# A change to a kernel

A Trainium2 kernel in raw Bass. Each change is traced through the code before it is run; then its result is given, and at the end why.

## The reference

~~~python
import numpy as np
import jax
import jax.numpy as jnp
def _softmax(x, axis=-1):
    return jax.nn.softmax(x, axis=axis)
def _gelu(x):
    return jax.nn.gelu(x, approximate=True)
def _silu(x):
    return jax.nn.silu(x)
def _sigmoid(x):
    return jax.nn.sigmoid(x)
def _layernorm(x, axis=-1, eps=1e-05):
    m = jnp.mean(x, axis=axis, keepdims=True)
    v = jnp.var(x, axis=axis, keepdims=True)
    return (x - m) / jnp.sqrt(v + eps)
def _scatter_add(tgt, idx, src, axis=0):
    return tgt.at[idx].add(src)
def _segment_sum(src, seg, n):
    return jax.ops.segment_sum(src, seg, n)
kernel_name = 'mk_adj_preln_d1_adj_r2_c8da03'
def setup_inputs(seed: int=0):
    np.random.seed(seed)
    _w = jnp.asarray
    def _rec_inputs():
        import jax
        import jax.numpy as jnp
        _gk = jax.random.key(seed)
        x = -0.006082 + 1.001 * jax.random.normal(jax.random.fold_in(_gk, 1), (8192, 64), jnp.float32)
        _a = jax.random.bernoulli(jax.random.fold_in(_gk, 2), 0.000488281, (8192, 8192))
        adj = _a.astype(jnp.int32)
        return (x, adj)
    x, adj = _rec_inputs()
    def _L0_gnn_setup():
        import jax, jax.numpy as jnp
        import numpy as np
        ALPHA = 0.2
        NEG_INF = -9000000000000000.0
        key = jax.random.key(seed)
        k1, k2, k3, k4 = jax.random.split(key, 4)
        N, F_IN, F_OUT = (512, 64, 64)
        h = jax.random.normal(k1, (N, F_IN), dtype=jnp.float32)
        adj = jax.random.randint(k2, (N, N), 0, 2, dtype=jnp.int32)
        lim_W = 1.414 * np.sqrt(6.0 / (F_IN + F_OUT))
        W = jax.random.uniform(k3, (F_IN, F_OUT), minval=-lim_W, maxval=lim_W, dtype=jnp.float32)
        lim_a = 1.414 * np.sqrt(6.0 / (2 * F_OUT + 1))
        a = jax.random.uniform(k4, (2 * F_OUT, 1), minval=-lim_a, maxval=lim_a, dtype=jnp.float32)
        return {'h': h, 'adj': adj, 'W': W, 'a': a}
    _L0_gnn_all = _L0_gnn_setup()
    _L0_gnn_in = {k: v for k, v in _L0_gnn_all.items() if k in ('W', 'a')}
    del _L0_gnn_all
    return {'x': x, 'adj': adj, 'L0_gnn_W': _L0_gnn_in['W'], 'L0_gnn_a': _L0_gnn_in['a']}
def reference(x, adj, L0_gnn_W, L0_gnn_a):
    import jax
    import jax.numpy as jnp
    def _L0_gnn_ref(h, adj, W, a):
        import jax, jax.numpy as jnp
        import numpy as np
        ALPHA = 0.2
        NEG_INF = -9000000000000000.0
        F_OUT = W.shape[1]
        Wh = h @ W
        a1, a2 = (a[:F_OUT, 0], a[F_OUT:, 0])
        e = (Wh @ a1)[:, None] + (Wh @ a2)[None, :]
        e = jax.nn.leaky_relu(e, negative_slope=ALPHA)
        scores = jnp.where(adj > 0, e, jnp.float32(NEG_INF))
        attention = jax.nn.softmax(scores, axis=1)
        h_prime = attention @ Wh
        return jax.nn.elu(h_prime)
    h = jnp.maximum(_layernorm(x, axis=-1), 0.0)
    x = x + _L0_gnn_ref(h, adj, L0_gnn_W, L0_gnn_a)
    return x
_drawn_inputs = setup_inputs
def setup_inputs(seed=0):
    import zlib
    import numpy as np
    out = dict(_drawn_inputs(seed))
    spreads = {}
    factors = {}
    for name, (base, spread) in spreads.items():
        noise = np.random.default_rng([zlib.crc32(name.encode()), seed]).standard_normal(out[name].shape)
        drawn = base * np.exp(spread * noise) if base else spread * noise
        out[name] = jnp.asarray(drawn.astype(out[name].dtype))
    for name, factor in factors.items():
        out[name] = (out[name] * factor).astype(out[name].dtype)
    return out
~~~

## The kernel

This version passes the check below. Parts that the changes do not touch are left out, as marked.

~~~python
from contextlib import ExitStack
import concourse.bass as bass
from concourse import mybir
ALU = mybir.AluOpType
ACT = mybir.ActivationFunctionType
AX = mybir.AxisListType
F32 = mybir.dt.float32
BF16 = mybir.dt.bfloat16
F16 = mybir.dt.float16
I32 = mybir.dt.int32
P = 128
ALPHA = 0.2
EPS = 1e-5
BIG = 2.0 ** 40
TOP = 2.0 ** 15
LEAST = 2.0 ** -14
SPLIT = 2.0 ** 11
MASKED = -4.5e16
def build_gat(nc, x, adj, W, a, out, s_nodes):
    N, F = x.shape
    FE = F + 1
# ... lines 22 to 44 stand in the diff
            return ctx.enter_context(nc.sbuf_tensor(name, shape, dt))
        def sem(name):
            return ctx.enter_context(nc.semaphore(name))
        adj_ring = sb("adj_ring", [P, RC, K, CJ], I32)
        san = sb("san", [P, RC, K, CJ], BF16)
        srow = sb("srow", [P, N])
        Wh = sb("Wh", [P, JB, FX])
        V = sb("V", [P, JB, 3 * FP], F16)
        rings = sb("rings", [P, 2 * RU + BU, WU], BF16)
        mask = rings[:, 0:RU]
        up = rings[:, RU:2 * RU]
        step = rings[:, 2 * RU:2 * RU + BU]
        flat = rings[:, :, :].rearrange("p r w -> p (r w)").bitcast(F32)
        xh = flat[:, 0:JB * F].rearrange("p (r f) -> p r f", f=F)
        sq = san[:, :, :, :].rearrange("p s k j -> p (s k j)").bitcast(F32).rearrange("p (r f) -> p r f", f=F)
        hT = V[:, :, :].rearrange("p j v -> p (j v)")[:, 0:2 * (JB // 2) * P].bitcast(F32)
# ... lines 61 to 67 stand in the diff
        Wx = sb("Wx", [P, 2 * FX])
        a_sb = sb("a_sb", [F, 2])
        eps = sb("eps", [P, 1])
        stat = sb("stat", [P, 5, JB])
# ... lines 72 to 76 left out
        uu = sb("uu", [P, 4, JB])
        nt = sb("nt", [P, JB])
        bt = sb("bt", [P, JB])
        yy = sb("yy", [P, JB, 2])
# ... lines 81 to 105 stand in the diff
        s_x = [sem(f"x_loaded_{b}") for b in range(NR)]
        s_w = sem("weights_loaded")
        s_id0 = sem("identity_cleared")
# ... lines 109 to 136 left out
        s_small = sem("small_columns_ready")
        s_yy = sem("exponents_ready")
        s_ab = sem("alpha_beta_ready")
        s_umin = sem("umin_ready")
        s_flag = sem("flag_ready")
        s_ab4 = sem("alpha_beta_of_low_parts_ready")
        s_Y = [sem(f"Y_{h}_ready") for h in range(2)]
        s_hi = [sem(f"high_{h}_ready") for h in range(2)]
        s_lo = [sem(f"low_{h}_ready") for h in range(2)]
        s_V = sem("V_negated")
        s_tree = sem("tree_step")
        s_adj = [sem(f"adj_loaded_{s}") for s in range(RC)]
        s_san = [sem(f"chunk_sanitized_{s}") for s in range(RC)]
        s_T = [sem(f"unit_transposed_{u}") for u in range(BU)]
        s_mask = sem("masks_written")
        s_stepA = sem("steps_written_by_ScalarE")
        s_stepV = sem("steps_written_by_VectorE")
# ... lines 154 to 162 stand in the diff
        s_neg = sem("negative_part_ready")
        s_exp = sem("exp_ready")
        s_res = sem("result_ready")
        s_out = sem("out_stored")
# ... lines 167 to 174 stand in the diff
            @block.sync
            def _(sp):
                xs = x.rearrange("(r p) f -> p r f", p=P)
                with nc.allow_non_contiguous_dma(reason="rows of x, 256 bytes each"):
                    for b in range(NR):
                        sp.dma_start(xh[:, b * RR:(b + 1) * RR, :], xs[:, b * RR:(b + 1) * RR, :])\
                            .then_inc(s_x[b], 16)
                def load(g, q):
                    for s in range(RC):
                        sp.wait_ge(s_san[s], ONE + g * QG + q)
                        sp.dma_start(adj_ring[:, s], adj_v[g, :, :, bass.ds((q * RC + s) * CJ, CJ)])\
                            .then_inc(s_adj[s], 16)
                load(0, 0)
                sp.wait_ge(s_sT, 1)
                sp.dma_start(s_nodes.rearrange("(j p) -> j p", p=P), sT[:, :]).then_inc(s_snode, 16)
                sp.wait_ge(s_snode, 16)
                for c, done in ((slice(0, WI), s_srow0), (slice(WI, N), s_srow)):
                    sp.dma_start(srow[:, c], s_nodes[c].partition_broadcast(P)).then_inc(done, 16)
                with sp.Fori(1, QG) as q:
                    load(0, q)
# ... lines 195 to 200 stand in the diff
                nc.gpsimd.memset(ident[:, :], 0.0).then_inc(s_id0, 1)
                nc.gpsimd.memset(identb[:, :], 0.0).then_inc(s_id0, 1)
                nc.gpsimd.memset(ones[:, :], 1.0).then_inc(s_const, 1)
                nc.gpsimd.memset(zerob[:, :], 0.0).then_inc(s_const, 1)
                nc.gpsimd.memset(Wx[:, :], 0.0).then_inc(s_const, 1)
                nc.gpsimd.memset(eps[:, :], EPS).then_inc(s_const, 1)
                nc.gpsimd.memset(tot[:, F:FE], float(N)).then_inc(s_const, 1)
                nc.gpsimd.memset(ext[:, 2:3], 0.0).then_inc(s_const, 1)
                pool.wait_ge(s_id0, 2)
                for m in (ident, identb):
                    nc.gpsimd.affine_select(out=m[:, :], in_=m[:, :], compare_op=ALU.not_equal, fill=1.0, base=0,
                                            pattern=[[-1, P]], channel_multiplier=1).then_inc(s_const, 1)
                pool.wait_ge(s_const, 8)
                pool.wait_ge(s_w, 48)
# ... lines 215 to 253 stand in the diff
                    nc.gpsimd.tensor_tensor(sums[:, :, :], parts[:, :, 0], parts[:, :, 1], ALU.add).then_inc(s_fix, 1)
# ... lines 255 to 286 stand in the diff
                    act.dma_start(a_sb[:, :], a.rearrange("(c f) o -> f (c o)", c=2)).then_inc(s_w, 16)
                def squares(b):
                    r = slice(b * RR, (b + 1) * RR)
                    act.wait_ge(s_xc, b + 1)
                    nc.scalar.activation(sq[:, r], xh[:, r], ACT.Square).then_inc(s_sq, 1)
                def copy_hT(b):
                    act.wait_ge(s_hT, b + 1)
                    nc.scalar.activation(hT[:, b * PR * P:(b + 1) * PR * P].rearrange("p (b w) -> p b w", b=2),
                                         hT_ps[b % 2], ACT.Relu).then_inc(s_hTc, 1)
                def deviation(b):
                    r = slice(b * RR, (b + 1) * RR)
                    act.wait_ge(s_var, b + 1)
                    nc.scalar.activation(stat[:, 3, r], stat[:, 2, r], ACT.Sqrt, bias=eps[:, :],
                                         scale=1.0 / F).then_inc(s_std, 1)
                act.wait_ge(s_wp, 1)
                nc.scalar.activation(WT[:, :], psum[0:F, 7, 0:P], ACT.Copy).then_inc(s_wt, 1)
# ... lines 303 to 305 left out
                nc.scalar.activation(Wx[0:F, F:FX], psum[0:F, 7, P:P + 2], ACT.Copy).then_inc(s_wx, 1)
                nc.scalar.activation(Wx[F:P, FX + F:2 * FX], psum[F:P, 7, P:P + 2], ACT.Copy).then_inc(s_wx, 1)
# ... lines 308 to 313 left out
                deviation(NR - 1)
                act.wait_ge(s_norm, 2)
                nc.scalar.activation(ext[0:F, 2:3], norm2[:, :], ACT.Sqrt, scale=float(F)).then_inc(s_sq2, 1)
                act.wait_ge(s_sTp, 1)
                nc.scalar.activation(sT[:, :], psum[0:JB, 1, 0:P], ACT.Copy).then_inc(s_sT, 1)
                act.wait_ge(s_lim, 1)
                t_all = Wh[:, :, F + 1]
                nc.scalar.activation(uu[:, 0], t_all, ACT.Exp, bias=lim[:, 3:4]).then_inc(s_u, 1)
# ... lines 322 to 382 stand in the diff
                    dve.wait_ge(s_x[b], 16)
                    nc.vector.reduce_sum(stat[:, 0, r], xh[:, r], axis=AX.X).then_inc(s_sum, 1)
                    dve.wait_ge(s_sum, b + 1)
                    nc.vector.tensor_scalar(stat[:, 1, r], stat[:, 0, r], -1.0 / F, None, ALU.mult).then_inc(s_nm, 1)
                    dve.wait_ge(s_nm, b + 1)
                    nc.vector.tensor_tensor(xh[:, r], xh[:, r], stat[:, 1, r].unsqueeze(2).to_broadcast([P, RR, F]),
                                            ALU.add).then_inc(s_xc, 1)
                def variance(b):
                    r = slice(b * RR, (b + 1) * RR)
                    dve.wait_ge(s_sq, b + 1)
                    nc.vector.reduce_sum(stat[:, 2, r], sq[:, r], axis=AX.X).then_inc(s_var, 1)
                def copy_Wh(b):
                    r = slice(b * RR, (b + 1) * RR)
                    dve.wait_ge(s_std, b + 1)
                    nc.vector.reciprocal(stat[:, 4, r], stat[:, 3, r]).then_inc(s_rstd, 1)
# ... lines 398 to 421 left out
                dve.wait_ge(s_Whc, 2 * NR)
# ... lines 423 to 426 left out
                nc.vector.tensor_scalar(ext[:, 1:2], ext[:, 1:2], -1.0, None, ALU.mult).then_inc(s_ext, 1)
                dve.wait_ge(s_extp, 1)
                nc.vector.tensor_reduce(ext2[:, 0:1], psum[0:3, 0, 0:P], AX.X, ALU.max).then_inc(s_ext, 1)
                dve.wait_ge(s_ext, 4)
                nc.vector.tensor_scalar(extd[:, :], ident[0:3, 0:3], ext2[:, 0:1], None, ALU.mult).then_inc(s_ext, 1)
                dve.wait_ge(s_extp, 2)
                nc.vector.tensor_copy(lim[:, 0:3], psum[:, 0, P:P + 3]).then_inc(s_ext, 1)
                dve.wait_ge(s_ext, 6)
                nc.vector.tensor_scalar(lim[:, 3:4], lim[:, 0:1], -1.0, None, ALU.mult)
                nc.vector.tensor_scalar(lim[:, 4:5], lim[:, 0:1], -ALPHA, None, ALU.mult)
                nc.vector.tensor_scalar(lim[:, 5:6], lim[:, 2:3], 1.0, 1.0 / (TOP * SPLIT), ALU.max, ALU.mult).then_inc(s_lim, 1)
                dve.wait_ge(s_lim, 1)
                nc.vector.reciprocal(lim[:, 6:7], lim[:, 5:6]).then_inc(s_lim, 1)
                dve.wait_ge(s_u, 2)
# ... lines 441 to 457 stand in the diff
                                            ALU.mult).then_inc(s_V, 1)
                s_all = Wh[:, :, F]
                nc.vector.tensor_scalar(yy[:, :, 0], s_all, lim[:, 0:1], 1 - ALPHA, ALU.add, ALU.mult).then_inc(s_yy, 1)
                dve.wait_ge(s_yy, 1)
                nc.vector.tensor_scalar(yy[:, :, 1], yy[:, :, 0], -1.0, 0.0, ALU.mult, ALU.min).then_inc(s_ext, 1)
                dve.wait_ge(s_ext, 7)
                nc.vector.tensor_scalar(yy[:, :, 0], yy[:, :, 0], 0.0, None, ALU.min).then_inc(s_yy, 1)
                nc.vector.tensor_scalar(nt[:, :], Wh[:, :, F + 1], -1.0, None, ALU.mult).then_inc(s_ext, 1)
                low_parts(0)
                dve.wait_ge(s_umin, 1)
                nc.vector.tensor_scalar(flag[:, :], umin[:, :], lim[:, 6:7], LEAST * SPLIT, ALU.mult, ALU.is_lt)\
                    .then_inc(s_flag, 1)
                dve.wait_ge(s_srow0, 16)
# ... lines 471 to 513 stand in the diff
                    pe.sem_inc(v, ONE)
                pe.wait_ge(s_w, 48)
                pe.wait_ge(s_const, 8)
                nc.tensor.transpose(psum[0:F, 7, 0:P], W2[:, :], ident[:, :]).then_inc(s_wp, 1)
                pe.wait_ge(s_wt, 1)
                nc.tensor.matmul(psum[:, 7, P:P + 2], WT[:, :], a_sb[:, :], start=True, stop=True).then_inc(s_wp, 1)
                def transpose_round(b):
# ... lines 521 to 523 left out
                    for c in range(PR):
                        r = 2 * (b * PR + c)
                        last = nc.tensor.transpose(hT_ps[b % 2][:, c // 4, (c % 4) * P:(c % 4 + 1) * P],
                                                   xh[:, r:r + 2, :].rearrange("p r f -> p (r f)"), ident[:, :])
                    last.then_inc(s_hT, 1)
                def Wh_half_rounds(b):
                    pe.wait_ge(s_hTc, b + 1)
                    for i in range(2):
                        if b:
                            pe.wait_ge(s_Whc, 2 * b + i - 1)
                        for c in range(HP):
                            last = nc.tensor.matmul(Wh_ps[i][:, c // (HP // 2), (c % (HP // 2)) * 2 * FX:
                                                             (c % (HP // 2) + 1) * 2 * FX],
                                                    pair(b * PR + i * HP + c), Wx[:, :], start=True, stop=True)
                        last.then_inc(s_Wh, 1)
# ... lines 539 to 544 left out
                pe.wait_ge(s_Whc, 2 * NR)
                nc.tensor.transpose(psum[0:JB, 1, 0:P], Wh[:, :, F], ident[:, :]).then_inc(s_sTp, 1)
                pe.wait_ge(s_ext, 3)
                pe.wait_ge(s_sq2, 1)
                nc.tensor.transpose(psum[0:3, 0, 0:P], ext[:, :], ident[:, :]).then_inc(s_extp, 1)
                pe.wait_ge(s_ext, 5)
                nc.tensor.matmul(psum[:, 0, P:P + 3], ones[0:3, :], extd[:, :], start=True, stop=True).then_inc(s_extp, 1)
                def transpose_unit(m, u):
# ... lines 553 to 577 stand in the diff
                        if u + LEAD < BU:
                            transpose_unit(m, u + LEAD)
                        elif not last:
# ... lines 581 to 593 stand in the diff
                for u in range(LEAD):
                    transpose_unit(0, u)
                with pe.Fori(0, G - 1) as g:
                    open_group(g)
                    with pe.Fori(0, QG) as q:
                        body(g * QG + q, q)
                    close_group()
                open_group(G - 1)
                with pe.Fori(0, QG - 1) as q:
# ... lines 603 to 635 left out
        with nc.Block() as general:
# ... lines 637 to 646 left out
            def _(act):
                with act.If(needed(act)):
# ... lines 649 to 651 left out
                    with act.Fori(0, JB) as i:
                        act.wait_ge(g_dve, i * DSTEPS + 6)
                        for r in range(NR):
                            nc.scalar.activation(score[:, r * Q:(r + 1) * Q], score[:, r * Q:(r + 1) * Q], ACT.Exp,
                                                 bias=rowmax).then_inc(g_prob, 1)
# ... lines 657 to 665 left out
            def _(dve):
                with dve.If(needed(dve)):
# ... lines 668 to 676 left out
                    with dve.Fori(0, JB) as i:
                        def after(k):
                            dve.wait_ge(g_dve, i * DSTEPS + k)
# ... lines 680 to 713 left out
            def _(pe):
                with pe.If(needed(pe)):
                    for r in range(NR):
                        if r >= 2:
                            pe.wait_ge(g_even if r % 2 == 0 else g_odd, r // 2)
                        for j in range(RR):
                            jb = r * RR + j
                            last = nc.tensor.transpose(half[r % 2][:, j // 4, (j % 4) * P:(j % 4 + 1) * P],
# ... lines 722 to 725 left out
                    with pe.Fori(0, JB) as i:
                        pe.wait_ge(g_res, ONE + i)
                        for r in range(NR):
# ... lines 729 to 731 left out
                            for j in range(RR):
                                jb = r * RR + j
                                last = nc.tensor.transpose(half[r % 2][:, j // 4, (j % 4) * P:(j % 4 + 1) * P],
# ... lines 735 to 738 left out
                        for jb in range(JB):
                            last = nc.tensor.matmul(acc1, probT[:, jb * P:(jb + 1) * P], Wh1[:, jb, :],
# ... lines 741 to 758 left out
~~~

## The check

Each version is built for the chip and then run in the instruction-level simulator with its race detector on. The run must end, and the outputs must be finite and agree with the reference within bounds. A version can fail by a data race, a semaphore race, a deadlock, NaN or inf, wrong values, a read of memory that it has not written, or a refusal by the build. The simulator fills memory that was never written with NaN and refuses most reads of bytes that still belong to an earlier tile.

## Change 1, to the kernel above

~~~diff
--- before.py
+++ after.py
@@ -22,23 +22,29 @@
     FX = F + 2
     FP = 2 * FE
     JB = N // P
-    K = 4
+    K = 8
     G = JB // K
     WI = P * K
-    E = 2
-    WU = E * WI
+    KE = K // 2
+    WU = WI
     UC = 2
-    CJ = UC * E * P
+    CJ = UC * P
     RC = 4
+    TB = 2
     RU = 4
     BU = RC * UC
-    QG = JB // (BU * E)
+    QG = JB // BU
+    AS = (0, 2, 3, 5, 6)
+    VS = [u for u in range(BU) if u not in AS]
+    DN = (1, 5)
+    NS = 3
+    NA = (2 * K + NS - 1) // NS
     LEAD = RU - 1
     NR = 4
     RR = JB // NR
     PR = RR // 2
     HP = PR // 2
-    assert JB % (BU * E) == 0 and JB % K == 0 and BU % RU == 0 and 2 * F == P and QG == NR and HP % 2 == 0
+    assert JB % BU == 0 and JB % K == 0 and BU % RU == 0 and 2 * F == P and HP % 2 == 0 and TB + NA == 8
     ctx = ExitStack()
     with ctx:
         def sb(name, shape, dt=F32):
@@ -61,7 +67,7 @@
         ident = sb("ident", [P, P])
         identb = sb("identb", [P, P], BF16)
         ones = sb("ones", [P, P])
-        zerob = sb("zerob", [P, 2 * FP], BF16)
+        zerob = sb("zerob", [P, NS * FP], BF16)
         W2 = sb("W2", [P, F])
         WT = sb("WT", [F, P])
         WT2 = sb("WT2", [F, F])
@@ -81,25 +87,27 @@
         ab = sb("ab", [P, JB, 2, 2])
         umin = sb("umin", [P, 1])
         flag = sb("flag", [P, 1], I32)
-        YT = sb("YT", [P, 2 * RR * FE])
-        Y = YT[:, :].rearrange("p (h r f) -> p h r f", h=2, f=FE)
-        tree = YT[:, 0:JB // 2 * F].rearrange("p (j f) -> p j f", f=F)
+        pool_mem = sb("pool_mem", [P, 4 * BU * FE])
+        Y = pool_mem[:, :].rearrange("p (b h r f) -> p b h r f", b=2, h=2, f=FE)
+        tree = pool_mem[:, 0:JB // 2 * F].rearrange("p (j f) -> p j f", f=F)
+        acc_sb = pool_mem[:, 0:2 * K * FP]
+        wh_sum = sb("wh_sum", [P, F])
         sT = sb("sT", [JB, P])
         tot = sb("tot", [P, FE])
-        acc_sb = sb("acc_sb", [P, K, 2 * FP])
-        xg = sb("xg", [P, K, F])
-        parts = sb("parts", [P, K, 2, FE])
-        sums = sb("sums", [P, K, FE])
-        fixd = sb("fixd", [P, K, FE])
-        lone = sb("lone", [P, K])
-        rden = sb("rden", [P, K])
-        hp = sb("hp", [P, K, F])
-        neg = sb("neg", [P, K, F])
-        res = sb("res", [P, K, F])
+        xg = sb("xg", [P, KE, F])
+        parts = sb("parts", [P, KE, 2, FE])
+        sums = sb("sums", [P, KE, FE])
+        fixd = sb("fixd", [P, KE, FE])
+        lone = sb("lone", [P, KE])
+        rden = sb("rden", [P, KE])
+        hp = sb("hp", [P, KE, F])
+        neg = sb("neg", [P, KE, F])
+        res = sb("res", [P, KE, F])
         psum = ctx.enter_context(nc.psum_tensor("psum", [P, 8, 512], F32))
-        adjT = [psum[:, s, :].bitcast(BF16) for s in range(RU)]
-        acc = [psum[:, 4 + k, 0:2 * FP] for k in range(K)]
-        total_ps = psum[:, 4, 2 * FP:2 * FP + F]
+        adjT = [psum[:, s, :].bitcast(BF16) for s in range(TB)]
+        sum_bank = [psum[:, TB + b, :] for b in range(NA)]
+        total_ps = sum_bank[NA - 1][:, FP:FP + F]
+        spare = adj_ring[:, :, :, :].rearrange("p s k j -> p (s k j)").bitcast(F32)
         hT_ps = [psum[:, 0:2, :], psum[:, 2:4, :]]
         Wh_ps = [psum[:, 4:6, :], psum[:, 6:8, :]]
         half = [psum[:, 0:4, :], psum[:, 4:8, :]]
@@ -154,9 +162,11 @@
         s_up = sem("ups_written")
         s_P = [sem(f"unit_multiplied_{u}") for u in range(RU)]
         s_group = sem("groups_summed")
-        s_evac = sem("acc_banks_copied")
-        s_accsb = sem("acc_sb_written")
-        s_tot = sem("total_copied")
+        s_evac = [sem(f"sum_bank_{b}_copied") for b in range(NA)] + [sem("total_copied")]
+        s_down = sem("downs_written")
+        s_xl = sem("x_of_last_group_loaded")
+        s_tail = sem("step_of_last_group")
+        s_lneg = sem("exp_of_last_group_ready")
         s_xg = sem("xg_loaded")
         s_fix = sem("pool_step")
         s_rden = sem("denominators_inverted")
@@ -167,8 +177,15 @@
         ONE = 1
         STEPS = 9
         adj_v = adj.rearrange("(g k p) j -> g p k j", p=P, k=K)
-        x_v = x.rearrange("(g k p) f -> g p k f", p=P, k=K)
-        out_v = out.rearrange("(g k p) f -> g p k f", p=P, k=K)
+        x_v = x.rearrange("(c k p) f -> c p k f", p=P, k=KE)
+        out_v = out.rearrange("(c k p) f -> c p k f", p=P, k=KE)
+        TSTEPS = 11
+        cuts = [2 * K * FE, K * FE, K * FE, K * F, K * F, K * F, K * F]
+        at = [sum(cuts[:i]) for i in range(len(cuts) + 1)]
+        lparts = spare[:, at[0]:at[1]].rearrange("p (k f) -> p k f", f=FE)
+        lsum, lfix = [spare[:, at[i]:at[i + 1]].rearrange("p (k f) -> p k f", f=FE) for i in (1, 2)]
+        lx, lhp, lneg, lres = [spare[:, at[i]:at[i + 1]].rearrange("p (k f) -> p k f", f=F) for i in (3, 4, 5, 6)]
+        llone, lrden = spare[:, at[7]:at[7] + K], spare[:, at[7] + K:at[7] + 2 * K]
         def pair(c):
             return hT[:, c * P:(c + 1) * P]
         with nc.Block() as block:
@@ -195,6 +212,13 @@
                 with sp.Fori(1, G) as g:
                     with sp.Fori(0, QG) as q:
                         load(g, q)
+                for v in s_san:
+                    sp.wait_ge(v, ONE + G * QG)
+                last = slice((G - 1) * WI, N)
+                sp.dma_start(lx, x[last].rearrange("(k p) f -> p k f", p=P)).then_inc(s_xl, 16)
+                sp.wait_ge(s_tail, TSTEPS)
+                sp.dma_start(out[last].rearrange("(k p) f -> p k f", p=P), lres).then_inc(s_xl, 16)
+                sp.wait_ge(s_xl, 32)
             @block.gpsimd
             def _(pool):
                 pool.sem_inc(s_fix, ONE)
@@ -215,39 +239,41 @@
                 nc.gpsimd.tensor_copy(Wx[0:F, 0:F], W2[0:F, :]).then_inc(s_Wcopy, 1)
                 nc.gpsimd.tensor_copy(Wx[F:P, FX:FX + F], W2[F:P, :]).then_inc(s_Wcopy, 1)
                 pool.wait_ge(s_us, 1)
-                for r in range(NR):
-                    b = slice(r * RR, (r + 1) * RR)
+                for r in range(QG):
+                    b = slice(r * BU, (r + 1) * BU)
                     for h in range(2):
                         if r == 0 and h == 0:
                             continue
-                        if r:
-                            pool.wait_ge(s_lo[h], r)
-                        nc.gpsimd.tensor_tensor(Y[:, h, :, 0:F], Wh[:, b, 0:F],
-                                                uu[:, 2 + h, b].unsqueeze(2).to_broadcast([P, RR, F]), ALU.mult)
-                        nc.gpsimd.tensor_copy(Y[:, h, :, F], uu[:, 2 + h, b]).then_inc(s_Y[h], 1)
+                        if r >= 2:
+                            pool.wait_ge(s_lo[h], r - 1)
+                        nc.gpsimd.tensor_tensor(Y[:, r % 2, h, :, 0:F], Wh[:, b, 0:F],
+                                                uu[:, 2 + h, b].unsqueeze(2).to_broadcast([P, BU, F]), ALU.mult)
+                        nc.gpsimd.tensor_copy(Y[:, r % 2, h, :, F], uu[:, 2 + h, b]).then_inc(s_Y[h], 1)
                 for h in range(2):
-                    pool.wait_ge(s_lo[h], NR)
+                    pool.wait_ge(s_lo[h], QG)
                 nc.gpsimd.tensor_tensor(tree[:, :, :], Wh[:, 0:JB // 2, 0:F], Wh[:, JB // 2:JB, 0:F],
                                         ALU.add).then_inc(s_tree, 1)
                 w, n = JB // 4, 1
                 while w >= 1:
                     pool.wait_ge(s_tree, n)
-                    nc.gpsimd.tensor_tensor(tree[:, 0:w, :], tree[:, 0:w, :], tree[:, w:2 * w, :],
-                                            ALU.add).then_inc(s_tree, 1)
+                    nc.gpsimd.tensor_tensor(tree[:, 0:w, :] if w > 1 else wh_sum[:, :].unsqueeze(1), tree[:, 0:w, :],
+                                            tree[:, w:2 * w, :], ALU.add).then_inc(s_tree, 1)
                     w, n = w // 2, n + 1
                 pool.wait_ge(s_ab, 1)
                 nc.gpsimd.tensor_scalar(ab[:, :, :, 1], ab[:, :, :, 0], 1.0 / SPLIT, None, ALU.mult).then_inc(s_ab4, 1)
                 pool.wait_ge(s_ab4, 1)
-                for g in range(G):
+                for c in range(2 * (G - 1)):
                     def after(k):
-                        pool.wait_ge(s_fix, ONE + g * STEPS + k)
-                    pool.dma_start(xg[:, :, :], x_v[g]).then_inc(s_xg, 16)
-                    pool.wait_ge(s_accsb, g + 1)
-                    acc_v = acc_sb[:, :, :].rearrange("p k (s f) -> p (k s) f", f=FE)
-                    nc.gpsimd.tensor_tensor(acc_v, acc_v, ab[:, g * K:(g + 1) * K].rearrange("p k s h -> p (k s h)")
-                                            .unsqueeze(2).to_broadcast([P, 4 * K, FE]), ALU.mult).then_inc(s_fix, 1)
+                        pool.wait_ge(s_fix, ONE + c * STEPS + k)
+                    pool.dma_start(xg[:, :, :], x_v[c]).then_inc(s_xg, 16)
+                    for v in s_evac:
+                        pool.wait_ge(v, ONE + c // 2 + 1)
+                    mine = acc_sb[:, c % 2 * KE * 2 * FP:(c % 2 + 1) * KE * 2 * FP]
+                    acc_v = mine.rearrange("p (k f) -> p k f", f=FE)
+                    nc.gpsimd.tensor_tensor(acc_v, acc_v, ab[:, c * KE:(c + 1) * KE].rearrange("p k s h -> p (k s h)")
+                                            .unsqueeze(2).to_broadcast([P, 4 * KE, FE]), ALU.mult).then_inc(s_fix, 1)
                     after(1)
-                    acc_h = acc_sb[:, :, :].rearrange("p k (s h f) -> p (k s) h f", h=2, f=FE)
+                    acc_h = mine.rearrange("p (k h f) -> p k h f", h=2, f=FE)
                     nc.gpsimd.tensor_tensor(parts[:, :, :, :].rearrange("p k s f -> p (k s) f"), acc_h[:, :, 0],
                                             acc_h[:, :, 1], ALU.add).then_inc(s_fix, 1)
                     after(2)
@@ -255,32 +281,33 @@
                     after(3)
                     nc.gpsimd.tensor_scalar(lone[:, :], sums[:, :, F], 0.0, None, ALU.is_equal).then_inc(s_fix, 1)
                     after(4)
-                    nc.gpsimd.tensor_tensor(fixd[:, :, :], lone[:, :].unsqueeze(2).to_broadcast([P, K, FE]),
-                                            tot[:, :].unsqueeze(1).to_broadcast([P, K, FE]), ALU.mult).then_inc(s_fix, 1)
+                    nc.gpsimd.tensor_tensor(fixd[:, :, :], lone[:, :].unsqueeze(2).to_broadcast([P, KE, FE]),
+                                            tot[:, :].unsqueeze(1).to_broadcast([P, KE, FE]), ALU.mult).then_inc(s_fix, 1)
                     after(5)
                     nc.gpsimd.tensor_tensor(fixd[:, :, :], fixd[:, :, :], sums[:, :, :], ALU.add).then_inc(s_fix, 1)
-                    pool.wait_ge(s_rden, g + 1)
-                    nc.gpsimd.tensor_tensor(hp[:, :, :], fixd[:, :, 0:F], rden[:, :].unsqueeze(2).to_broadcast([P, K, F]),
+                    pool.wait_ge(s_rden, c + 1)
+                    nc.gpsimd.tensor_tensor(hp[:, :, :], fixd[:, :, 0:F], rden[:, :].unsqueeze(2).to_broadcast([P, KE, F]),
                                             ALU.mult).then_inc(s_fix, 1)
                     after(7)
                     nc.gpsimd.tensor_scalar(neg[:, :, :], hp[:, :, :], 0.0, None, ALU.min).then_inc(s_neg, 1)
                     nc.gpsimd.tensor_scalar(hp[:, :, :], hp[:, :, :], 0.0, -1.0, ALU.max, ALU.add).then_inc(s_fix, 1)
                     after(8)
-                    pool.wait_ge(s_xg, 16 * g + 16)
+                    pool.wait_ge(s_xg, 16 * c + 16)
                     nc.gpsimd.tensor_tensor(hp[:, :, :], hp[:, :, :], xg[:, :, :], ALU.add).then_inc(s_fix, 1)
                     after(STEPS)
-                    pool.wait_ge(s_exp, g + 1)
-                    if g:
-                        pool.wait_ge(s_out, 16 * g)
+                    pool.wait_ge(s_exp, c + 1)
+                    if c:
+                        pool.wait_ge(s_out, 16 * c)
                     nc.gpsimd.tensor_tensor(res[:, :, :], hp[:, :, :], neg[:, :, :], ALU.add).then_inc(s_res, 1)
-                    pool.wait_ge(s_res, g + 1)
-                    pool.dma_start(out_v[g], res[:, :, :]).then_inc(s_out, 16)
-                pool.wait_ge(s_out, 16 * G)
+                    pool.wait_ge(s_res, c + 1)
+                    pool.dma_start(out_v[c], res[:, :, :]).then_inc(s_out, 16)
+                pool.wait_ge(s_out, 16 * 2 * (G - 1))
             @block.scalar
             def _(act):
                 for v in s_san:
                     act.sem_inc(v, ONE)
-                act.sem_inc(s_evac, K)
+                for v in s_evac[:NA // 2]:
+                    act.sem_inc(v, ONE)
                 for h in range(2):
                     act.dma_start(W2[h * F:(h + 1) * F, :], W).then_inc(s_w, 16)
                 with nc.allow_non_contiguous_dma(reason="128 numbers"):
@@ -322,61 +349,64 @@
                 nc.scalar.activation(uu[:, 1], t_all, ACT.Exp, bias=lim[:, 4:5], scale=ALPHA).then_inc(s_u, 1)
                 nc.scalar.activation(bt[:, :], t_all, ACT.Copy, scale=BIG).then_inc(s_small, 1)
                 def high_parts(r):
-                    b = slice(r * RR, (r + 1) * RR)
+                    b = slice(r * BU, (r + 1) * BU)
                     for h in range(2):
                         act.wait_ge(s_Y[h], r + 1)
-                        nc.scalar.activation(V[:, b, 2 * h * FP:2 * h * FP + FE], Y[:, h], ACT.Copy,
+                        nc.scalar.activation(V[:, b, 2 * h * FP:2 * h * FP + FE], Y[:, r % 2, h], ACT.Copy,
                                              scale=1.0 / SPLIT).then_inc(s_hi[h], 1)
                 high_parts(0)
                 act.wait_ge(s_yy, 2)
                 nc.scalar.activation(ab[:, :, :, 0], yy[:, :, :], ACT.Exp).then_inc(s_ab, 1)
                 nc.scalar.activation(umin[:, :], lim[:, 1:2], ACT.Exp, bias=lim[:, 3:4], scale=-1.0)\
                     .then_inc(s_umin, 1)
-                def prepare(m, g, q):
+                def prepare(m, g, q, parts_of=None):
                     for s in range(RC):
-                        u = UC * s
-                        act.wait_ge(s_up, m * BU + u + 1)
+                        mine = [u for u in range(UC * s, UC * (s + 1)) if u in AS]
+                        if mine:
+                            act.wait_ge(s_up, m * BU + mine[-1] + 1)
                         act.wait_ge(s_adj[s], 16 * m + 16)
                         act.wait_ge(s_T[UC * s + UC - 1], ONE + m)
                         nc.scalar.activation(san[:, s], adj_ring[:, s], ACT.Relu).then_inc(s_san[s], 1)
-                        for e in range(E):
-                            last = nc.scalar.activation(step[:, u, e * WI:(e + 1) * WI], srow[:, bass.ds(g * WI, WI)],
-                                                        ACT.Relu, bias=bt[:, bass.ds(q * BU * E + u * E + e, 1)],
-                                                        scale=BIG)
-                        last.then_inc(s_stepA, 1)
+                        for u in mine:
+                            nc.scalar.activation(step[:, u], srow[:, bass.ds(g * WI, WI)], ACT.Relu,
+                                                 bias=bt[:, bass.ds(q * BU + u, 1)], scale=BIG).then_inc(s_stepA, 1)
+                        if s == 1 and parts_of is not None:
+                            high_parts(parts_of)
                 def copy_sums(g):
                     act.wait_ge(s_group, g + 1)
-                    act.wait_ge(s_fix, ONE + g * STEPS)
-                    nc.scalar.activation(tot[:, 0:F], total_ps, ACT.Copy).then_inc(s_tot, 1)
-                    for k in range(K):
-                        nc.scalar.activation(acc_sb[:, k], acc[k], ACT.Copy).then_inc(s_evac, 1)
-                    act.wait_ge(s_evac, K + (g + 1) * K)
-                    act.wait_ge(s_tot, g + 1)
-                    act.sem_inc(s_accsb, 1)
-                def exp_part(g):
-                    act.wait_ge(s_neg, g + 1)
+                    act.wait_ge(s_fix, ONE + g * 2 * STEPS)
+                    for b in range(NA // 2):
+                        nc.scalar.activation(acc_sb[:, b * NS * FP:(b + 1) * NS * FP], sum_bank[b][:, 0:NS * FP],
+                                             ACT.Copy).then_inc(s_evac[b], 1)
+                def exp_part(c):
+                    act.wait_ge(s_neg, c + 1)
                     nc.scalar.activation(neg[:, :, :], neg[:, :, :], ACT.Exp).then_inc(s_exp, 1)
                 act.wait_ge(s_var, NR)
                 act.wait_ge(s_small, 1)
                 act.wait_ge(s_hT, NR)
                 act.wait_ge(s_srow0, 16)
                 for q in range(QG):
-                    prepare(q, 0, q)
-                    if q + 1 < NR:
-                        high_parts(q + 1)
+                    prepare(q, 0, q, parts_of=q + 1 if q + 1 < QG else None)
                 act.wait_ge(s_srow, 16)
                 with act.Fori(0, G - 1) as g:
                     prepare((g + 1) * QG, g + 1, 0)
                     copy_sums(g)
-                    prepare((g + 1) * QG + 1, g + 1, 1)
-                    prepare((g + 1) * QG + 2, g + 1, 2)
-                    exp_part(g)
-                    prepare((g + 1) * QG + 3, g + 1, 3)
+                    with act.Fori(1, 4) as q:
+                        prepare((g + 1) * QG + q, g + 1, q)
+                    exp_part(2 * g)
+                    with act.Fori(4, 6) as q:
+                        prepare((g + 1) * QG + q, g + 1, q)
+                    exp_part(2 * g + 1)
+                    with act.Fori(6, QG) as q:
+                        prepare((g + 1) * QG + q, g + 1, q)
                 copy_sums(G - 1)
-                exp_part(G - 1)
+                act.wait_ge(s_tail, 9)
+                nc.scalar.activation(lneg, lneg, ACT.Exp).then_inc(s_lneg, 1)
             @block.vector
             def _(dve):
-                dve.sem_inc(s_mask, RU)
+                dve.sem_inc(s_mask, TB)
+                for v in s_evac[NA // 2:]:
+                    dve.sem_inc(v, ONE)
                 dve.sem_inc(s_up, BU)
                 def centre(b):
                     r = slice(b * RR, (b + 1) * RR)
@@ -441,17 +471,17 @@
                 dve.wait_ge(s_lim, 2)
                 nc.vector.tensor_scalar(uu[:, 2:4], uu[:, 0:2], lim[:, 6:7], None, ALU.mult).then_inc(s_us, 1)
                 dve.wait_ge(s_us, 1)
-                r = slice(0, RR)
-                nc.vector.tensor_tensor(Y[:, 0, :, 0:F], Wh[:, r, 0:F],
-                                        uu[:, 2, r].unsqueeze(2).to_broadcast([P, RR, F]), ALU.mult)
-                nc.vector.tensor_copy(Y[:, 0, :, F], uu[:, 2, r]).then_inc(s_Y[0], 1)
+                r = slice(0, BU)
+                nc.vector.tensor_tensor(Y[:, 0, 0, :, 0:F], Wh[:, r, 0:F],
+                                        uu[:, 2, r].unsqueeze(2).to_broadcast([P, BU, F]), ALU.mult)
+                nc.vector.tensor_copy(Y[:, 0, 0, :, F], uu[:, 2, r]).then_inc(s_Y[0], 1)
                 def low_parts(r):
-                    b = slice(r * RR, (r + 1) * RR)
+                    b = slice(r * BU, (r + 1) * BU)
                     for h in range(2):
                         o = 2 * h * FP
                         dve.wait_ge(s_hi[h], r + 1)
                         nc.vector.scalar_tensor_tensor(out=V[:, b, o + FE:o + FP], in0=V[:, b, o:o + FE],
-                                                       scalar=-SPLIT, in1=Y[:, h], op0=ALU.mult, op1=ALU.add)\
+                                                       scalar=-SPLIT, in1=Y[:, r % 2, h], op0=ALU.mult, op1=ALU.add)\
                             .then_inc(s_lo[h], 1)
                     dve.wait_ge(s_lo[1], r + 1)
                     nc.vector.tensor_scalar(V[:, b, FP:2 * FP], V[:, b, 2 * FP:3 * FP], -1.0, None,
@@ -471,43 +501,98 @@
                 dve.wait_ge(s_ext, 8)
                 dve.wait_ge(s_hT, NR)
                 def take_up(m, u):
-                    dve.wait_ge(s_mask, RU + m * BU + u + 1)
-                    dve.wait_ge(s_stepV if u % 2 else s_stepA, m * (BU // 2) + u // 2 + 1)
+                    dve.wait_ge(s_mask, TB + m * BU + u + 1)
+                    if u in AS:
+                        dve.wait_ge(s_stepA, m * len(AS) + AS.index(u) + 1)
+                    else:
+                        dve.wait_ge(s_stepV, m * len(VS) + VS.index(u) + 1)
                     nc.vector.tensor_tensor(up[:, u % RU], mask[:, u % RU], step[:, u], ALU.min).then_inc(s_up, 1)
+                def take_down(m, u):
+                    dve.wait_ge(s_up, BU + m * BU + u + 1)
+                    nc.vector.tensor_tensor(mask[:, u % RU], mask[:, u % RU], up[:, u % RU],
+                                            ALU.subtract).then_inc(s_down, 1)
                 def mask_unit(m, g, q, u):
                     dve.wait_ge(s_T[u], ONE + m + 1)
                     dve.wait_ge(s_P[u % RU], ONE + m * (BU // RU) + u // RU)
-                    nc.vector.tensor_scalar(mask[:, u % RU], adjT[u % RU], 0.0, None, ALU.is_gt).then_inc(s_mask, 1)
-                    if u % 2:
+                    nc.vector.tensor_scalar(mask[:, u % RU], adjT[u % TB], 0.0, None, ALU.is_gt).then_inc(s_mask, 1)
+                    if u - 2 in DN:
+                        take_down(m, u - 2)
+                    if u in VS:
                         dve.wait_ge(s_up, m * BU + u + 1)
-                        for e in range(E):
-                            last = nc.vector.tensor_scalar(step[:, u, e * WI:(e + 1) * WI],
-                                                           srow[:, bass.ds(g * WI, WI)],
-                                                           nt[:, bass.ds(q * BU * E + u * E + e, 1)], None,
-                                                           ALU.is_ge)
-                        last.then_inc(s_stepV, 1)
+                        nc.vector.tensor_scalar(step[:, u], srow[:, bass.ds(g * WI, WI)],
+                                                nt[:, bass.ds(q * BU + u, 1)], None, ALU.is_ge).then_inc(s_stepV, 1)
                     if u:
                         take_up(m, u - 1)
+                def copy_sums(g):
+                    dve.wait_ge(s_group, g + 1)
+                    dve.wait_ge(s_fix, ONE + g * 2 * STEPS)
+                    for b in range(NA // 2, NA):
+                        w = min(NS * FP, 2 * K * FP - b * NS * FP)
+                        nc.vector.tensor_copy(acc_sb[:, b * NS * FP:b * NS * FP + w], sum_bank[b][:, 0:w])\
+                            .then_inc(s_evac[b], 1)
+                    nc.vector.tensor_copy(tot[:, 0:F], total_ps).then_inc(s_evac[NA], 1)
                 def masks(g, first, bodies):
                     with dve.Fori(first, first + bodies) as q:
                         for u in range(BU):
                             mask_unit(g * QG + q, g, q, u)
                         take_up(g * QG + q, BU - 1)
-                def invert(g):
-                    dve.wait_ge(s_fix, ONE + g * STEPS + 6)
+                def invert(c):
+                    dve.wait_ge(s_fix, ONE + c * STEPS + 6)
                     nc.vector.reciprocal(rden[:, :], fixd[:, :, F]).then_inc(s_rden, 1)
                 for q in range(QG):
                     for u in range(BU):
                         mask_unit(q, 0, q, u)
-                        if u == BU // 2 and q + 1 < NR:
-                            low_parts(q + 1)
+                    if q + 1 < QG:
+                        low_parts(q + 1)
                     take_up(q, BU - 1)
                 dve.wait_ge(s_srow, 16)
                 with dve.Fori(0, G - 1) as g:
-                    masks(g + 1, 0, 2)
-                    invert(g)
-                    masks(g + 1, 2, QG - 2)
-                invert(G - 1)
+                    for u in range(BU):
+                        if u == LEAD:
+                            copy_sums(g)
+                        mask_unit((g + 1) * QG, g + 1, 0, u)
+                    take_up((g + 1) * QG, BU - 1)
+                    masks(g + 1, 1, 1)
+                    invert(2 * g)
+                    masks(g + 1, 2, 2)
+                    invert(2 * g + 1)
+                    masks(g + 1, 4, QG - 4)
+                copy_sums(G - 1)
+                def after(k):
+                    dve.wait_ge(s_tail, k)
+                for v in s_evac:
+                    dve.wait_ge(v, ONE + G)
+                dve.wait_ge(s_xl, 16)
+                last = slice((G - 1) * K, G * K)
+                acc_v = acc_sb.rearrange("p (k f) -> p k f", f=FE)
+                nc.vector.tensor_tensor(acc_v, acc_v, ab[:, last].rearrange("p k s h -> p (k s h)").unsqueeze(2)
+                                        .to_broadcast([P, 4 * K, FE]), ALU.mult).then_inc(s_tail, 1)
+                after(1)
+                acc_h = acc_sb.rearrange("p (k h f) -> p k h f", h=2, f=FE)
+                nc.vector.tensor_tensor(lparts, acc_h[:, :, 0], acc_h[:, :, 1], ALU.add).then_inc(s_tail, 1)
+                after(2)
+                lparts_s = lparts.rearrange("p (k s) f -> p k s f", s=2)
+                nc.vector.tensor_tensor(lsum, lparts_s[:, :, 0], lparts_s[:, :, 1], ALU.add).then_inc(s_tail, 1)
+                after(3)
+                nc.vector.tensor_scalar(llone, lsum[:, :, F], 0.0, None, ALU.is_equal).then_inc(s_tail, 1)
+                after(4)
+                nc.vector.tensor_tensor(lfix, llone.unsqueeze(2).to_broadcast([P, K, FE]),
+                                        tot[:, :].unsqueeze(1).to_broadcast([P, K, FE]), ALU.mult).then_inc(s_tail, 1)
+                after(5)
+                nc.vector.tensor_tensor(lfix, lfix, lsum, ALU.add).then_inc(s_tail, 1)
+                after(6)
+                nc.vector.reciprocal(lrden, lfix[:, :, F]).then_inc(s_tail, 1)
+                after(7)
+                nc.vector.tensor_tensor(lhp, lfix[:, :, 0:F], lrden.unsqueeze(2).to_broadcast([P, K, F]),
+                                        ALU.mult).then_inc(s_tail, 1)
+                after(8)
+                nc.vector.tensor_scalar(lneg, lhp, 0.0, None, ALU.min).then_inc(s_tail, 1)
+                nc.vector.scalar_tensor_tensor(out=lhp, in0=lhp, scalar=0.0, in1=lx, op0=ALU.max,
+                                               op1=ALU.add).then_inc(s_tail, 1)
+                after(10)
+                dve.wait_ge(s_lneg, 1)
+                nc.vector.scalar_tensor_tensor(out=lres, in0=lneg, scalar=-1.0, in1=lhp, op0=ALU.add,
+                                               op1=ALU.add).then_inc(s_tail, 1)
             @block.tensor
             def _(pe):
                 for v in s_T + s_P:
@@ -553,25 +638,34 @@
                     if u % UC == 0:
                         pe.wait_ge(s_san[u // UC], ONE + m + 1)
                     pe.wait_ge(s_mask, m * BU + u + 1)
-                    for e in range(E):
-                        for k in range(K):
-                            c = (u % UC) * E + e
-                            b = e * K + k
-                            last = nc.tensor.transpose(adjT[u % RU][:, b * P:(b + 1) * P],
-                                                       san[:, u // UC, k, c * P:(c + 1) * P], identb[:, :])
+                    for k in range(K):
+                        c = u % UC
+                        last = nc.tensor.transpose(adjT[u % TB][:, k * P:(k + 1) * P],
+                                                   san[:, u // UC, k, c * P:(c + 1) * P], identb[:, :])
                     last.then_inc(s_T[u], 1)
+                def add_to_sums(i, n, edges, values):
+                    done = 0
+                    while done < n:
+                        b, c = (i + done) // NS, (i + done) % NS
+                        w = min(n - done, NS - c)
+                        inst = nc.tensor.matmul(sum_bank[b][:, c * FP:(c + w) * FP], edges,
+                                                values[:, done * FP:(done + w) * FP], start=False, stop=False,
+                                                skip_group_check=True)
+                        done += w
+                    return inst
                 def multiply_unit(m, u, q):
                     if u == 0:
                         pe.wait_ge(s_V, q + 1)
-                    pe.wait_ge(s_up, BU + m * BU + u + 1)
-                    for e in range(E):
-                        v = V[:, bass.ds(q * BU * E + u * E + e, 1), :].rearrange("p o v -> p (o v)")
-                        for k in range(K):
-                            b = e * K + k
-                            nc.tensor.matmul(acc[k][:, FP:2 * FP], mask[:, u % RU, b * P:(b + 1) * P],
-                                             v[:, 2 * FP:3 * FP], start=False, stop=False, skip_group_check=True)
-                            last = nc.tensor.matmul(acc[k], up[:, u % RU, b * P:(b + 1) * P], v[:, 0:2 * FP],
-                                                    start=False, stop=False, skip_group_check=True)
+                    if u in DN:
+                        pe.wait_ge(s_down, m * len(DN) + DN.index(u) + 1)
+                    else:
+                        pe.wait_ge(s_up, BU + m * BU + u + 1)
+                    v = V[:, bass.ds(q * BU + u, 1), :].rearrange("p o v -> p (o v)")
+                    for k in range(K):
+                        mask_k = mask[:, u % RU, k * P:(k + 1) * P]
+                        up_k = up[:, u % RU, k * P:(k + 1) * P]
+                        add_to_sums(2 * k + 1, 1, mask_k, v[:, 2 * FP:3 * FP])
+                        last = add_to_sums(2 * k, 1 if u in DN else 2, up_k, v[:, 0:2 * FP])
                     last.then_inc(s_P[u % RU], 1)
                 def body(m, q, last=False):
                     for u in range(BU):
@@ -581,13 +675,15 @@
                             transpose_unit(m + 1, u + LEAD - BU)
                         multiply_unit(m, u, q)
                 def open_group(g):
-                    for k in range(K):
-                        pe.wait_ge(s_evac, g * K + k + 1)
-                        nc.tensor.matmul(acc[k], identb[:, :], zerob[:, :], start=True, stop=False,
+                    for b in range(NA):
+                        pe.wait_ge(s_evac[b], ONE + g)
+                        if b == NA - 1:
+                            pe.wait_ge(s_evac[NA], ONE + g)
+                        nc.tensor.matmul(sum_bank[b][:, 0:NS * FP], identb[:, :], zerob[:, :], start=True, stop=False,
                                          skip_group_check=True)
                 def close_group():
                     pe.wait_ge(s_tree, 6)
-                    nc.tensor.matmul(total_ps, ones[:, :], tree[:, 0, :], start=False, stop=True,
+                    nc.tensor.matmul(total_ps, ones[:, :], wh_sum[:, :], start=False, stop=True,
                                      skip_group_check=True).then_inc(s_group, 1)
                 pe.wait_ge(s_lim, 1)
                 pe.wait_ge(s_sT, 1)
~~~

### Trace

**Step 1. The hunks in order.**
- Constants: K 8, G 8, KE 4, WI = WU = 1024, CJ 256, BU 8, QG 8, TB 2, NS 3, NA 6, AS (0,2,3,5,6), VS [1,4,7], DN (1,5).
- Buffers: `pool_mem` holds `Y`, `tree` and `acc_sb`; `wh_sum` is new; `zerob` widens; the epilogue tiles are KE blocks long.
- PSUM: `adjT` on banks 0-1, `sum_bank` on 2-7; `spare` views `adj_ring`.
- Semaphores: seven `s_evac`, plus `s_down`, `s_xl`, `s_tail`, `s_lneg`; `s_accsb` and `s_tot` go.
- SP: loads x of the last group and stores its result.
- Pool: eight rounds of Y, tree into `wh_sum`, fourteen half-group chunks.
- ScalarE: steps for AS units, half of the bank copies.
- VectorE: `take_down`, the other copies, the last group's tail.
- PE: `add_to_sums`, waits on `s_down`, per-bank `open_group`.

**Step 2. Shapes and space.** With N=8192, F=64: FE=65, FP=130, JB=64. `pool_mem` is 4·8·65 = 2080 floats, `acc_sb` needs 2·8·130 = 2080, and `tree` 2048. `YT` was also 2080, while the separate `acc_sb` of 4160 bytes per partition disappears against 260 more for `zerob` and 256 for `wh_sum`. SBUF use falls. `adj_ring` stays 4·8·256 words. The `spare` cuts end at 4128+16 of 8192 words. The assert gives TB+NA = 8.

**Step 3. Do the slots of the sums fit and mean the same?** There are 16 slots, three to a bank, 390 columns, below the 512 that the Trainium skill's PSUM page gives a bank. For k=1, `add_to_sums(2, 2, ...)` takes b=0, c=2, w=1, then b=1, c=0: no matmul crosses a bank. For k=7, slot 14 is bank 4 c=2 and slot 15 is bank 5 c=0. The copies put bank b at 390b; bank 5 has w = min(390, 2080−1950) = 130. Slot order is therefore k-major with 4·FE per k, as `acc_v` expects against `ab` "(k s h)". `total_ps` occupies columns 130-193 of bank 5, inside the 390 that `open_group` zeroes with `start=True`; its bits are set and `start=False` adds onto zero. The one clearing matmul per bank precedes every accumulation there. Closed.

**Step 4. Is the DN path the same arithmetic?** V columns FP:2FP are minus columns 2FP:3FP. An ordinary unit adds mask·V[2FP:3FP] − up·V[2FP:3FP] to slot 2k+1. A DN unit replaces mask by mask−up, adds that product there, and adds only `up` times the first FP columns to slot 2k (n=1). The sums agree, barring rounding of a fractional step.

**Step 5. Is the in-place `take_down` ordered?** `take_down(m,1)` runs in `mask_unit(3)`; `take_up(1)` ran in `mask_unit(2)`. Its wait `s_up >= BU+m*BU+2` covers the read-after-write. Unit 5 goes in `mask_unit(7)`. PE waits `s_down` 2m+1 or 2m+2 before reading; the next overwrite waits `s_P`. At u=1 PE first transposes unit 4, which needs masks 0-2, and then waits for `mask_unit(3)`, whose T[3] was issued at u=0. At u=5 it waits for mask 7, and T[7] came at u=4. No cycle.

**Step 6. Does a two-bank transposition ring hold with LEAD 3?** `s_mask` starts at 2. Unit u waits m·8+u+1, so unit 2 waits for mask 0, which has read bank 0. Unit 8 (next m, unit 0) waits for mask 6. In the prologue, unit 2 waits for VectorE's mask 0, needing only T[0] and the initial `s_P`. PE at u waits for mask u+1, which needs multiplication u−3, already issued. Reader and writer never share a bank.

**Step 7. Step counters.** For m=0, ScalarE issues 0,2,3,5,6, which increments `s_stepA` to 1..5, matching `AS.index`; at m=63 the last value is 320 on both sides. Slot reuse waits for the last unit of each pair: s=1 waits m·8+4, the up of unit 3 in m−1. VS has its own `s_up` wait. The block index q·8+u equals the adjacency column block (q·4+s)·2+c.

**Step 8. Can the Y double buffer race or lock?** Pool round r waits `s_lo[h] >= r-1`, the low part of r−2, itself after `s_hi`; so both readers have left buffer r%2. ScalarE reaches `high_parts(q+1)` inside `prepare(q)`, needing Y round q+1, which needs low part q−1, issued by VectorE at the end of iteration q−2. At q=1: round 2 needs low part 0, issued before the loop. At q=6: round 7 needs low part 5, from the end of iteration 4. `low_parts(q+1)` before `take_up(q,7)` depends on nothing that up provides. PE gets `s_V` 8 at q=7.

**Step 9. `acc_sb` over Y and `tree`.** Both copiers wait `s_group`, raised by the matmul behind `s_tree >= 6`; increments are 1 plus w=16,8,4,2,1, so six marks `wh_sum` written and the tree read. Pool began the tree after `s_lo >= 8`. PE now reads `wh_sum`, which nothing overwrites, in every group.

**Step 10. Group boundary.** ScalarE finishes `prepare` of the next m' (needing, besides its adjacency loads, only T and ups of m'−1), then copies banks 0-2; VectorE masks units 0-2, which PE transposed before closing, then copies 3-5 and the total. PE `open_group` waits each `s_evac[b] >= 1+g`, and bank 5 also the total. Initial ones come from ScalarE for 0-2 and VectorE for 3-6. Pool waits 2+c//2 on all seven. Copies wait 1+18g in `s_fix`: both chunks of g−1 have done all nine steps, so `tot` and `acc_sb` are free. Different banks keep ScalarE, VectorE and PE from colliding.

**Step 11. Chunks 2g and 2g+1.** VectorE inverts after q=1 and q=3; ScalarE takes exponentials after q=3 and q=5. `invert(2g+1)` needs chunk 2g finished, hence `exp_part(2g)`, which ScalarE reaches after prepare q=3, needing of the ups only those up to q=2. `exp_part(2g+1)` follows prepare q=5, needing VectorE q=4, after that inversion. For g=6 these are chunks 12 and 13, Pool's last. No cycle.

**Step 12. The tail.** SP waits every `s_san >= 65`, so all reads of `adj_ring` are over and their loads had landed. It then loads `lx`; VectorE waits `s_xl` 16 before any write to `spare`, and `s_evac >= 9` before reading `acc_sb`. Eleven `s_tail` increments match TSTEPS. ScalarE starts at 9, when `lneg` exists; instruction 10 overwrites `lhp`, which `lneg`'s instruction read just before with no wait between, the same in-place pattern as Pool's `neg` and `hp` in the passing kernel; its own read of `lhp` is covered by `after(8)` and that of `lx` by `s_xl` 16. `lres` waits `after(10)` and `s_lneg`, giving exp(min)−1+max+x. SP stores after 11 and waits 32. Rows 7168-8191 are absent from Pool's chunks. `ab` and `tot` were ordered through `s_fix` and `s_evac`.

**Step 13. First use of banks 2-7.** PE has waited `s_Whc >= 2*NR`, `s_hTc`, `s_lim` and `s_sT`, so the readers of the hT, Wh and small regions precede `open_group(0)`. The lines of the general block's buffers are left out and not guessed at.

**Step 14. Weighing.** No printed line yields a fault. The riskiest new access is the reuse of `adj_ring` by the tail, closed by `sp.wait_ge(v, ONE + G * QG)` followed by `dve.wait_ge(s_xl, 16)`; next is `acc_sb` over the tree, closed by `pe.wait_ge(s_tree, 6)`. The forecast is a pass, with residual doubt over the left-out lines.

Verdict before the run: it passes the check (chance of passing: 82 in 100).

### Result

The version failed with a semaphore race.

~~~text
SemaphoreRace: Activation (I-775) waits for semaphore $140 Y_0_ready >= 1, which can be met by DVE (I-1384) (incremented it to 1) and also by Pool (I-206) (incremented it to 2): on hardware the wait may pass after either.
~~~

## Trying a fix

The message names ScalarE's wait in `high_parts(0)`, `s_Y[0] >= 1`. VectorE's round-0 copy raised the semaphore to 1 and Pool raised it to 2. Pool skips r=0, h=0, so its first increment belongs to r=1, h=0. The old `if r:` made that round wait for `s_lo[0] >= 1`, which follows ScalarE's wait. The changed `if r >= 2:` leaves only the shared `s_us` before it, so Pool may increment first and release ScalarE onto an unwritten `Y[:, 0, 0]`. Pool's increment must follow VectorE's. Waiting for `s_Y[0] >= 1` supplies exactly that and keeps the second buffer free of the low-part wait. `s_Y[1]` has Pool as its only incrementer, and each `s_evac` semaphore also has one incrementing engine.

~~~diff
--- before.py
+++ after.py
@@ -247,4 +247,6 @@
                         if r >= 2:
                             pool.wait_ge(s_lo[h], r - 1)
+                        elif h == 0:
+                            pool.wait_ge(s_Y[0], 1)
                         nc.gpsimd.tensor_tensor(Y[:, r % 2, h, :, 0:F], Wh[:, b, 0:F],
                                                 uu[:, 2 + h, b].unsqueeze(2).to_broadcast([P, BU, F]), ALU.mult)
~~~

The new wait runs once, at r=1 and h=0, where only VectorE can have raised `s_Y[0]`. Pool's later increments then follow the counted one. VectorE's write needs only `s_us` and earlier steps, so no cycle arises; counts and space stay unchanged. Later Pool rounds follow in order, and round 2 still waits for the low part before reusing the buffer. Remaining doubt rests on left-out lines and on faults behind this early stop. Chance of passing: 86 in 100.

The patched version passed the check.

The pass confirms that ordering Pool's round-1 increment of `s_Y[0]` behind VectorE's removes the race and adds no deadlock; the patched version was not run on a chip. The patch cures the fault. It adds one ordering: Pool's round 1, and everything Pool does after it, can no longer start before VectorE's round 0 of `Y[0]` is ready.

## Why change 1 failed

Where the increments are all +1, as on `s_Y[0]`, a wait for a count not yet known to be reached is safe only if each increment it did not count is ordered after the wait, or after the increments it counted. The message reports the breach. Before the change, Pool's wait on `s_lo[0]` gave the first order.

On a chip ScalarE could read `Y[:, 0, 0]` before VectorE has written it, because the engines synchronize only through semaphores; since Pool must first finish round 0 of h=1, that is possible rather than likely, and not run.

The trace in hindsight. Step 8 went wrong. It stated "Pool round r waits `s_lo[h] >= r-1`" and concluded that both readers had left the buffer. It tested the reuse of the two halves and deadlock, and never asked which engines raise `s_Y[0]`.

The code has that wait only for r of 2 or more, and r=1 was never run by hand: the trips shown were rounds 2 and 7. Two printed places would have shown the fault: `if r == 0 and h == 0: continue` in Pool's loop, and VectorE's `.then_inc(s_Y[0], 1)`. The buffer claim itself does no harm for r=1, which writes the other half.

Step 14's "No printed line yields a fault" falls with step 8. Step 7 is also loose, without effect here: `mine[-1]` is the last ScalarE unit of a pair, which for s=0 and s=3 is unit 0 and unit 6, not the pair's last unit.

To carry over. When double buffering loosens a producer's wait, list every engine that increments the ready semaphore and check the first rounds, since the removed wait may also have ordered two producers on one counter.
